# A change to a kernel

A Trainium2 kernel in Tile. Each change is traced through the code before it is run; then its result is given, and at the end why.

## The reference

~~~python
import numpy as np
import jax
import jax.numpy as jnp
def _softmax(x, axis=-1):
    return jax.nn.softmax(x, axis=axis)
def _gelu(x):
    return jax.nn.gelu(x, approximate=True)
def _silu(x):
    return jax.nn.silu(x)
def _sigmoid(x):
    return jax.nn.sigmoid(x)
def _layernorm(x, axis=-1, eps=1e-05):
    m = jnp.mean(x, axis=axis, keepdims=True)
    v = jnp.var(x, axis=axis, keepdims=True)
    return (x - m) / jnp.sqrt(v + eps)
def _scatter_add(tgt, idx, src, axis=0):
    return tgt.at[idx].add(src)
def _segment_sum(src, seg, n):
    return jax.ops.segment_sum(src, seg, n)
kernel_name = 'mk_recurrent_d1_jaxref_r8_1856e0'
def setup_inputs(seed: int=0):
    np.random.seed(seed)
    _w = jnp.asarray
    def _L0_attn_setup():
        import math
        import jax, jax.numpy as jnp
        import numpy as np
        N_HEADS = 32
        ALIBI_BIAS_MAX = 8
        def _alibi_slopes(n_heads, alibi_bias_max=8):
            _n = 2 ** math.ceil(math.log2(n_heads))
            m = jnp.arange(1, _n + 1, dtype=jnp.float32) * (alibi_bias_max / _n)
            slopes = 1.0 / jnp.power(2.0, m)
            if _n != n_heads:
                slopes = jnp.concatenate([slopes[1::2], slopes[::2]])[:n_heads]
            return slopes
        key = jax.random.key(seed)
        k1, k2, k3 = jax.random.split(key, 3)
        B, S, D = (1, 256, 512)
        x = jax.random.normal(k1, (B, S, D), dtype=jnp.float32)
        w_qkv = jax.random.normal(k2, (3 * D, D), dtype=jnp.float32) * 0.02
        b_qkv = jnp.zeros((3 * D,), dtype=jnp.float32)
        w_out = jax.random.normal(k3, (D, D), dtype=jnp.float32) * 0.02
        b_out = jnp.zeros((D,), dtype=jnp.float32)
        return {'x': x, 'w_qkv': w_qkv, 'b_qkv': b_qkv, 'w_out': w_out, 'b_out': b_out}
    _L0_attn_in = _L0_attn_setup()
    def _L0_ffn_setup():
        import jax, jax.numpy as jnp
        import numpy as np
        _TRIPLES = [(1, 2, 3), (1, 4, 5), (1, 7, 6), (2, 4, 6), (2, 5, 7), (3, 4, 7), (3, 6, 5)]
        def _oct_struct():
            S = np.zeros((8, 8, 8), np.float32)
            S[0, 0, 0] = 1.0
            for i in range(1, 8):
                S[0, i, i] = 1.0
                S[i, 0, i] = 1.0
                S[i, i, 0] = -1.0
            for a, b, c in _TRIPLES:
                for x, y, z in ((a, b, c), (b, c, a), (c, a, b)):
                    S[x, y, z] = 1.0
                    S[y, x, z] = -1.0
            return jnp.asarray(S)
        S_OCT = _oct_struct()
        N_EMBD = 512
        HIDDEN = 1366
        def ternary_dequant(W):
            scale = jnp.mean(jnp.abs(W))
            Wq = scale * jnp.clip(jnp.round(W / scale), -1.0, 1.0)
            return W + jax.lax.stop_gradient(Wq - W)
        def oct_ternary_linear(xp, W):
            Wq = ternary_dequant(W)
            M = jnp.einsum('jik,jod->koid', S_OCT, Wq)
            return jnp.einsum('...id,koid->...ko', xp, M)
        key = jax.random.key(seed)
        k1, k2, k3, k4 = jax.random.split(key, 4)
        B, T = (2, 256)
        d8, h8 = (N_EMBD // 8, HIDDEN // 8)
        std_in = 1.0 / np.sqrt(N_EMBD)
        std_h = 1.0 / np.sqrt(HIDDEN)
        return {'x': jax.random.normal(k1, (B, T, N_EMBD), jnp.float32), 'w_gate': jax.random.normal(k2, (8, h8, d8), jnp.float32) * std_in, 'w_up': jax.random.normal(k3, (8, h8, d8), jnp.float32) * std_in, 'w_down': jax.random.normal(k4, (8, d8, h8), jnp.float32) * std_h}
    _L0_ffn_in = _L0_ffn_setup()
    _d = {'L0_attn_x': _L0_attn_in['x'], 'L0_attn_w_qkv': _L0_attn_in['w_qkv'], 'L0_attn_b_qkv': _L0_attn_in['b_qkv'], 'L0_attn_w_out': _L0_attn_in['w_out'], 'L0_attn_b_out': _L0_attn_in['b_out'], 'L0_ffn_w_gate': _L0_ffn_in['w_gate'], 'L0_ffn_w_up': _L0_ffn_in['w_up'], 'L0_ffn_w_down': _L0_ffn_in['w_down']}
    _x0 = _d['L0_attn_x']
    _d['L0_attn_x'] = jax.random.normal(jax.random.fold_in(jax.random.key(seed), 1), (2, 1024, 512), dtype=_x0.dtype)
    del _x0
    return _d
def reference(L0_attn_x, L0_attn_w_qkv, L0_attn_b_qkv, L0_attn_w_out, L0_attn_b_out, L0_ffn_w_gate, L0_ffn_w_up, L0_ffn_w_down):
    def _L0_attn_ref(x, w_qkv, b_qkv, w_out, b_out):
        import math
        import jax, jax.numpy as jnp
        import numpy as np
        N_HEADS = 32
        ALIBI_BIAS_MAX = 8
        def _alibi_slopes(n_heads, alibi_bias_max=8):
            _n = 2 ** math.ceil(math.log2(n_heads))
            m = jnp.arange(1, _n + 1, dtype=jnp.float32) * (alibi_bias_max / _n)
            slopes = 1.0 / jnp.power(2.0, m)
            if _n != n_heads:
                slopes = jnp.concatenate([slopes[1::2], slopes[::2]])[:n_heads]
            return slopes
        B, S, D = x.shape
        H = N_HEADS
        hd = D // H
        qkv = jnp.einsum('bsd,od->bso', x, w_qkv) + b_qkv
        q, k, v = jnp.split(qkv, 3, axis=-1)
        q = q.reshape(B, S, H, hd)
        k = k.reshape(B, S, H, hd)
        v = v.reshape(B, S, H, hd)
        scale = 1.0 / math.sqrt(hd)
        scores = jnp.einsum('bqhd,bkhd->bhqk', q, k) * scale
        slopes = _alibi_slopes(H, ALIBI_BIAS_MAX)
        positions = jnp.arange(1 - S, 1, dtype=jnp.float32)
        alibi = slopes[:, None] * positions[None, :]
        scores = scores + alibi[None, :, None, :]
        causal = jnp.arange(S)[:, None] >= jnp.arange(S)[None, :]
        scores = jnp.where(causal[None, None, :, :], scores, jnp.float32(-1000000000.0))
        attn = jax.nn.softmax(scores, axis=-1)
        out = jnp.einsum('bhqk,bkhd->bqhd', attn, v).reshape(B, S, D)
        return jnp.einsum('bsd,od->bso', out, w_out) + b_out
    def _L0_ffn_ref(x, w_gate, w_up, w_down):
        import jax, jax.numpy as jnp
        import numpy as np
        _TRIPLES = [(1, 2, 3), (1, 4, 5), (1, 7, 6), (2, 4, 6), (2, 5, 7), (3, 4, 7), (3, 6, 5)]
        def _oct_struct():
            S = np.zeros((8, 8, 8), np.float32)
            S[0, 0, 0] = 1.0
            for i in range(1, 8):
                S[0, i, i] = 1.0
                S[i, 0, i] = 1.0
                S[i, i, 0] = -1.0
            for a, b, c in _TRIPLES:
                for x, y, z in ((a, b, c), (b, c, a), (c, a, b)):
                    S[x, y, z] = 1.0
                    S[y, x, z] = -1.0
            return jnp.asarray(S)
        S_OCT = _oct_struct()
        N_EMBD = 512
        HIDDEN = 1366
        def ternary_dequant(W):
            scale = jnp.mean(jnp.abs(W))
            Wq = scale * jnp.clip(jnp.round(W / scale), -1.0, 1.0)
            return W + jax.lax.stop_gradient(Wq - W)
        def oct_ternary_linear(xp, W):
            Wq = ternary_dequant(W)
            M = jnp.einsum('jik,jod->koid', S_OCT, Wq)
            return jnp.einsum('...id,koid->...ko', xp, M)
        B, T, D = x.shape
        xp = x.reshape(B, T, 8, D // 8)
        gate = oct_ternary_linear(xp, w_gate).reshape(B, T, -1)
        up = oct_ternary_linear(xp, w_up).reshape(B, T, -1)
        h = jax.nn.silu(gate) * up
        hp = h.reshape(B, T, 8, h.shape[-1] // 8)
        out = oct_ternary_linear(hp, w_down).reshape(B, T, D)
        return out
    x = L0_attn_x
    xn = _layernorm(x, axis=-1)
    s = _L0_attn_ref(xn, L0_attn_w_qkv, L0_attn_b_qkv, L0_attn_w_out, L0_attn_b_out)
    g = _silu(_L0_ffn_ref(xn, L0_ffn_w_gate, L0_ffn_w_up, L0_ffn_w_down))
    x = x + s * g
    return x
_drawn_inputs = setup_inputs
def setup_inputs(seed=0):
    import zlib
    import numpy as np
    out = dict(_drawn_inputs(seed))
    spreads = {'L0_attn_b_qkv': (0.0, 0.8), 'L0_attn_b_out': (0.0, 0.8)}
    factors = {'L0_attn_w_qkv': 8.0,
     'L0_attn_w_out': 8.0,
     'L0_ffn_w_gate': 5.778,
     'L0_ffn_w_up': 5.581,
     'L0_ffn_w_down': 5.571}
    for name, (base, spread) in spreads.items():
        noise = np.random.default_rng([zlib.crc32(name.encode()), seed]).standard_normal(out[name].shape)
        drawn = base * np.exp(spread * noise) if base else spread * noise
        out[name] = jnp.asarray(drawn.astype(out[name].dtype))
    for name, factor in factors.items():
        out[name] = (out[name] * factor).astype(out[name].dtype)
    return out
~~~

## The kernel

This version passes the check below. Parts that the changes do not touch are left out, as marked.

~~~python
from contextlib import ExitStack
import numpy as np
import concourse.bass as bass
import concourse.tile as tile
from concourse import mybir
from concourse.masks import make_identity
from concourse._compat import with_exitstack
F32 = mybir.dt.float32
F32R = mybir.dt.float32r
BF16 = mybir.dt.bfloat16
AF = mybir.ActivationFunctionType
ALU = mybir.AluOpType
AX = mybir.AxisListType
PSUM = bass.MemoryType.PSUM
DRAM = bass.MemoryType.DRAM
P = 128
B, S, D = 2, 1024, 512
NT = B * S
H, HD = 32, 16
NG = H // 4
KD = D // P
C8, H8 = D // 8, 170
HID = 8 * H8
NM = (HID + P - 1) // P
EPS = 1e-5
# ... lines 26 to 31 stand in the diff
    for i in range(1, 8):
        s[0, i, i] = 1.0
        s[i, 0, i] = 1.0
        s[i, i, 0] = -1.0
    for a, b, c in _TRIPLES:
        for x, y, z in ((a, b, c), (b, c, a), (c, a, b)):
# ... lines 38 to 40 left out
    for (j, i, k), sign in s.items():
        assert (i, k) not in terms
        terms[i, k] = (j, sign)
# ... lines 44 to 74 left out
):
    nc = tc.nc
    held = [True]
    act_, dve_, pool_, sp_ = (
        InOrder(tc, engine, held) for engine in (nc.scalar, nc.vector, nc.gpsimd, nc.sync)
    )
    def pe(ins):
        return tc.keep_in_program_order(ins)
# ... lines 83 to 85 left out
    const = ctx.enter_context(tc.tile_pool(name="const", bufs=1))
    dram = ctx.enter_context(tc.tile_pool(name="dram", bufs=1, space=DRAM))
    spill = ctx.enter_context(tc.tile_pool(name="spill", bufs=2, space=DRAM))
    aw = ctx.enter_context(tc.tile_pool(name="aw", bufs=1))
    wqp = ctx.enter_context(tc.tile_pool(name="wqp", bufs=1))
    stg = ctx.enter_context(tc.tile_pool(name="stg", bufs=2))
    vp = ctx.enter_context(tc.tile_pool(name="vp", bufs=2))
    pp = ctx.enter_context(tc.tile_pool(name="pp", bufs=3))
    op = ctx.enter_context(tc.tile_pool(name="op", bufs=2))
    wk = ctx.enter_context(tc.tile_pool(name="wk", bufs=2))
    ps_e = ctx.enter_context(tc.tile_pool(name="ps_e", bufs=3, space=PSUM))
    ps_x = ctx.enter_context(tc.tile_pool(name="ps_x", bufs=2, space=PSUM))
    ps_o = ctx.enter_context(tc.tile_pool(name="ps_o", bufs=1, space=PSUM))
    ps_m = ctx.enter_context(tc.tile_pool(name="ps_m", bufs=2, space=PSUM))
    ident = const.tile([P, P], F32, name="ident")
    make_identity(nc, ident)
    eps = const.tile([P, 1], F32, name="eps")
    dve_.memset(eps, EPS)
    ones = const.tile([64, P], F32, name="ones")
    dve_.memset(ones, 1.0)
    xnT = const.tile([P, KD, NT], F32, name="xnT")
# ... lines 107 to 112 stand in the diff
    def load_wq(gp, eng):
        t = wqp.tile([P, 2, KD, 2, 4, 32], F32, tag="wqr", name=f"wqr_{gp[0]}_{gp[1]}")
        for n in range(2):
            eng.dma_start(
                out=t[:, n].rearrange("p k w h e -> p (k w h e)"), in_=wqk[2 * gp[1] + n]
            )
        wq_raw[gp] = t
    def compact_wq(gp):
        t = wq_raw.pop(gp)
        w = wqp.tile([P, KD, 2, P], F32, tag="wq", name=f"wq_{gp[0]}_{gp[1]}")
        for n in range(2):
            for k in range(KD):
                pool_.tensor_copy(
                    w[:, k, :, n * 64 : (n + 1) * 64].rearrange("p w (h d) -> p w h d", d=HD),
                    t[:, n, k, :, :, 0:HD],
                )
        wq_tiles[gp] = w
    q_ring, k_ring = [], []
    def add_ring(pool, qs, ks):
        for n in range(qs):
# ... lines 133 to 144 stand in the diff
        sp_.dma_start(
            out=w,
            in_=wv.rearrange("(k p) n -> p k n", p=P)[:, :, n % 2 * 256 : n % 2 * 256 + 256],
        )
        wv_tiles[n] = w
    bqk_sb = aw.tile([P, 2, NP], F32, name="bqk_sb")
    bv_sb = aw.tile([P, D], F32, name="bv_sb")
    mask = aw.tile([P, 512], F32, name="mask")
    bo_sb = aw.tile([P, D], F32, name="bo_sb")
    scale = {n: aw.tile([P, 3], F32, name=f"sc_{n}") for n in "gud"}
    early = ctx.enter_context(tc.tile_pool(name="early", bufs=1))
    wop = ctx.enter_context(tc.tile_pool(name="wop", bufs=1))
    wo_sb = []
    x_tiles = {}
    def load_x(t, eng):
        tag = ("ot", "ot", "oT", "oT", "y", "y", "posb", "scr")[t if t < 8 else 2 + t % 4]
        xt = wk.tile([P, D], F32, tag=tag, name=f"xt_{t}", bufs=1 if t in (6, 7) else 2)
        eng.dma_start(out=xt, in_=x[t * P : (t + 1) * P, :])
        x_tiles[t] = xt
    warm = wk.tile([64, 1], F32, tag="rs1", name="warm")
    act_.activation(warm, ones[:, 0:1], AF.Sqrt)
    for t in range(8):
        load_x(t, sp_)
    load_wq((0, 0), act_)
    load_wv(0)
    for n in range(2):
        for i in range(4):
            sp_.dma_start(
                out=bqk_sb[n * 64 + i * HD : n * 64 + (i + 1) * HD, :, :],
                in_=bqk[i * 32 : i * 32 + HD, :].rearrange(
                    "d (w g n) -> d w g n", w=2, n=2
                )[:, :, :, n],
            )
    al_sb = stg.tile([P, S], F32, tag="st", name="al_sb")[0:H, :]
# ... lines 179 to 184 stand in the diff
    def measure(t, n):
        if t % n == 0:
            moments[t // n * n] = wk.tile([P, n, 2], F32, tag=f"mv{n}", name=f"mv_{t}")
        mv = moments[t // n * n]
        st = wk.tile([P, 6], F32, tag="lst", name=f"lst_{t}")
        dve_.bn_stats(st, x_tiles[t])
        dve_.bn_aggr(mv[:, t % n, :], st)
    def root(t, n):
        mv = moments[t]
        sd = wk.tile([P, n], F32, tag=f"sd{n}", name=f"sd_{t}")
        act_.activation(sd, mv[:, :, 1], AF.Sqrt, bias=eps)
        rs = wk.tile([P, n], F32, tag=f"rs{n}", name=f"rs_{t}")
        dve_.reciprocal(rs, sd)
        nb = wk.tile([P, n], F32, tag=f"nb{n}", name=f"nb_{t}")
        dve_.scalar_tensor_tensor(nb, mv[:, :, 0], -1.0, rs, ALU.mult, ALU.mult)
        moments[t] = rs, nb
    def normal(t, n):
        rs, nb = moments[t // n * n]
        i = t % n
        xt = x_tiles.pop(t)
        act_.activation(
# ... lines 206 to 225 stand in the diff
        for n, term in (("i", lambda r, c: TERMS[r, c][1]), ("d", lambda r, c: TERMS[c, r][1])):
            pool_.memset(sgn[n], 1.0)
            for row in range(8):
                for col in range(8):
                    if term(row, col) < 0:
                        lo = (row % 2) * 64
                        pool_.memset(sgn[n][lo : lo + 64, row // 2, col : col + 1], -1.0)
    w_tiles = {}
    def load_weight(src, name, eng):
        home, tag = (pp, "p") if name == "g" else (vp, "v")
# ... lines 236 to 242 left out
    def ternary_sum(name):
        w = w_tiles[name][0:64].rearrange("p j o -> p (j o)")
        part = wk.tile([64, 1], F32, tag="wsum", name=f"wsum_{name}")
        dve_.tensor_reduce(part, w, AX.X, ALU.add, apply_absolute_value=True)
        w_tiles[name, "sum"] = part
    def ternary_total(name):
        tot = ps_m.tile([P, 512], F32, tag="m", name=f"tot_{name}")
        part = w_tiles.pop((name, "sum"))
# ... lines 251 to 253 left out
        dve_.tensor_scalar_mul(sc[:, 0:1], tot[:, 0:1], n)
        dve_.tensor_scalar_mul(sc[:, 1:2], sc[:, 0:1], 0.5)
        dve_.tensor_scalar_mul(sc[:, 2:3], sc[:, 0:1], -0.5)
    def ternary_signs(name):
# ... lines 258 to 260 left out
        dve_.tensor_scalar(q, w, sc[:, 2:3], None, ALU.is_lt)
        dve_.scalar_tensor_tensor(w, w, sc[:, 1:2], q, ALU.is_gt, ALU.subtract)
    def keep_signs(n, name):
        sp_.dma_start(
# ... lines 265 to 267 left out
    def expand_down(kp, half):
        if half == 0:
            nat[kp] = wop.tile([P, 8, H8], F32, tag="wo", name=f"m_d_{kp}")
        for k in range(4 * half, 4 * half + 4):
            act_.activation(
# ... lines 273 to 319 left out
    def v_items(b, hh):
        box = {}
        def product(kt, c):
            if (b, hh) not in v_tiles:
                begin_v(b, hh)
            if c == 0:
                box[kt] = ps_m.tile([P, 512], F32, tag="m", name=f"pv_{b}_{hh}_{kt}")
            ps = box[kt]
# ... lines 328 to 352 left out
    def qk_items(b, gp):
        box = {}
        def product(which, c, kt):
            if (which, c, kt) == (0, 0, 0):
                if (b, gp) not in wq_tiles:
                    compact_wq((b, gp))
                parts[b, gp] = [
                    spill.tile([2, P, S], F32, tag=f"sp{w}", name=f"sp_{b}_{gp}_{w}")
                    for w in range(2)
                ]
            if kt == 0:
                box["ps"] = ps_m.tile([P, 512], F32, tag="m", name=f"pqk_{b}_{gp}_{which}_{c}")
            ps = box["ps"]
            pe(
                nc.tensor.matmul(
                    ps,
                    lhsT=wq_tiles[b, gp][:, kt, which, :],
                    rhs=xnT[:, kt, b * S + c * 512 : b * S + (c + 1) * 512],
                    start=(kt == 0),
                    stop=(kt == KD - 1),
# ... lines 373 to 375 left out
            if (which, c, kt) == (1, n > 1, KD - 1) and n < B * NP:
                load_wq((n // NP, n % NP), act_)
            if kt < KD - 1:
                return
            bias = bqk_sb[:, which, gp : gp + 1]
            st = stg.tile([P, 2, 512], F32R, tag="st", name=f"st_{b}_{gp}_{which}_{c}")
            act_.activation(st[:, 0, :], ps, AF.Identity, bias=bias)
            dve_.scalar_tensor_tensor(
                st[:, 1, :], ps, bias, st[:, 0, :].bitcast(F32), ALU.add, ALU.subtract
            )
            sp_.dma_start(
# ... lines 387 to 391 left out
        return [
            (858, lambda w=w, c=c, kt=kt: product(w, c, kt), "qk" if kt == KD - 1 else None)
            for w in range(2)
            for c in range(2)
            for kt in range(KD)
        ]
    def heads(t, l, g, first, n):
        lo = (g % 2) * 64
        return t[l, lo : lo + 64, first : first + n].rearrange("(h d) n -> d h n", d=HD)
    def fill_k(b, g, half):
        k = k_of(b, g, half)
        for r in range(4):
            sp_.dma_start(
                out=k[r * HD : (r + 1) * HD].bitcast(F32),
                in_=heads(parts[b, g // 2][1], r % 2, g, half * 512, 512),
            )
        sp_.dma_start(
# ... lines 409 to 414 stand in the diff
            sp_.dma_start(
                out=q[r * HD : (r + 1) * HD].bitcast(F32),
                in_=heads(parts[b, g // 2][0], r // 2, g, half * 512, 512),
            )
    def max_items(b, g, qc):
        tiles = {}
        def begin():
            for name in ("left", "mx")[1 - qc :]:
                tiles[name] = wk.tile([P, 4, 4], F32, tag=name, name=f"{name}_{b}_{g}_{qc}")
        def products(tl, first, count, c, n):
            ps = ps_x.tile([P, 512], F32, tag="x", name=f"s1_{b}_{g}_{4 * qc + tl}_{c}_{first}")
            for j in range(count):
                pe(
                    nc.tensor.matmul(
                        ps[:, j * n : (j + 1) * n],
                        lhsT=q_of(b, g, qc)[0 : NR - 2, first + j, tl * P : (tl + 1) * P],
                        rhs=k_of(b, g, c)[0 : NR - 2, first + j, :n],
                        start=True,
                        stop=True,
                    )
                )
            return ps[:, 0 : count * n].rearrange("p (h n) -> p h n", n=n)
        def left(tl, i):
# ... lines 438 to 444 stand in the diff
            n = (tl + 1) * P
            ps = products(tl, first, count, qc, n)
            block = ps[:, :, tl * P : n]
            dve_.tensor_tensor(
                block,
                block,
                mask[:, 384:512].rearrange("p (h n) -> p h n", h=1).to_broadcast([P, count, P]),
# ... lines 452 to 458 stand in the diff
            if qc:
                for i in range(4):
                    items.append((1, 512, False, lambda tl=tl, i=i: left(tl, i)))
            count = (4, 2, 1, 1)[tl]
            for i in range(0, 4, count):
                items.append(
                    (
                        count,
                        (tl + 1) * P,
                        True,
                        lambda tl=tl, i=i, count=count: diagonal(tl, i, count),
                    )
                )
        return items, tiles
    def split_max(b, g, qc, tiles):
# ... lines 474 to 500 stand in the diff
        d = 4 * qc
        return [((kt, 0, 512),) for kt in range(d)] + [
            ((d, 0, 512),),
            ((d + 1, 0, 384), (d + 3, 384, 128)),
            ((d + 2, 0, 256),),
        ]
    def banks_of(qc):
        found = []
        for n, cell in enumerate(cells_of(qc)):
            if cell[0][2] == 256:
                for i in (0, 2):
                    found.append((n, i, [(cell[0][0], i + j, 256 * j, 256) for j in range(2)]))
            else:
                for i in range(4):
                    found.append((n, i, [(kt, i, c0, w) for kt, c0, w in cell]))
        return found
    def exp_step(b, g, qc, n, i, pieces):
        q = q_of(b, g, qc)
        if i == 0:
            p_tiles[b, g, qc, n] = pp.tile(
                [P, 4, 512], F32, tag="p", name=f"p_{b}_{g}_{qc}_{n}"
            )
        ps = ps_e.tile([P, 512], F32, tag="e", name=f"s2_{b}_{g}_{qc}_{n}_{i}")
        for kt, h, c0, w in pieces:
            pe(
                nc.tensor.matmul(
                    ps[:, c0 : c0 + w],
# ... lines 528 to 549 stand in the diff
            po_tiles[b, g, qc] = ps_o.tile([P, 512], F32, tag="po", name=f"po_{b}_{g}_{qc}")
        po = po_tiles[b, g, qc]
        v = v_tiles[b, g // 4]
        p = p_tiles.pop((b, g, qc, n)).rearrange("p h n -> p (h n)")
        part = 256 if n == last else 512
        for kt, c0, w in cell:
            for i in range(4):
                h = (g % 4) * 4 + i
                pe(
                    nc.tensor.matmul(
                        po[32 * i : 32 * i + 32, 512 - w : 512],
                        lhsT=v[:, kt, h * VC : h * VC + 32],
# ... lines 562 to 566 left out
        if n == last:
            posb = wk.tile([P, 512], F32, tag="posb", name=f"posb_{b}_{g}_{qc}", bufs=1)
            act_.copy(posb, po)
            po_tiles[b, g, qc] = posb
    def normalise(b, g, qc):
        posb = po_tiles.pop((b, g, qc))
        o = op.tile([P, 4, 64], F32, tag="o", name=f"o_{b}_{g}_{qc}")
        pt = ps_m.tile([P, 4, 4, 32], F32, tag="m", name=f"pt_{b}_{g}_{qc}")
        for tl in range(4):
            pe(
                nc.tensor.transpose(
                    pt[:, tl, :, :].rearrange("p h e -> p (h e)"),
                    posb[:, tl * P : (tl + 1) * P],
                    ident,
                )
            )
        rl = wk.tile([P, 4, 4, 1], F32, tag="rl", name=f"rl_{b}_{g}_{qc}")
        dve_.reciprocal(rl, pt[:, :, :, HD : HD + 1])
        dve_.tensor_tensor(
            o.rearrange("p t (h d) -> p t h d", d=HD),
            pt[:, :, :, 0:HD],
            rl.to_broadcast([P, 4, 4, HD]),
            ALU.mult,
        )
        n = b * (S // P) + 4 * qc
        sp_.dma_start(
            out=att[n : n + 4, :, g * 64 : (g + 1) * 64].rearrange("t p n -> p t n"), in_=o
        )
    def out_items(b, qc):
        turned, fetched, box = {}, {}, {}
        def fetch(t):
            ot = wk.tile([P, D], F32, tag="ot", name=f"ot_{b}_{t}")
            sp_.dma_start(out=ot, in_=att[b * (S // P) + t])
# ... lines 600 to 615 left out
        def product(t, c):
            n = b * (S // P) + t
            if c == 0:
                box["now"] = ps_m.tile([P, 512], F32, tag="m", name=f"pout_{n}")
            ps = box["now"]
# ... lines 621 to 634 left out
        def first():
# ... lines 636 to 652 left out
    units = [(b, g, qc) for b in range(B) for g in range(NG) for qc in range(2)]
# ... lines 654 to 658 left out
    for _, _, qc in units:
# ... lines 660 to 670 left out
    def add(items, first, last, ok):
        first, last = max(first, -1), max(last, -1)
# ... lines 673 to 678 left out
    E, V, M = [0], [0], [0]
# ... lines 680 to 685 left out
    for b in range(B):
# ... lines 687 to 708 left out
        for n, qc in enumerate((0, 1) if b + 1 < B else (1, 0)):
            u = (b + 1) * 2 * NG + n
            first, last = (u - 1, u) if b + 1 == B else (u + 8 + 4 * n, u + 12 + 4 * n)
# ... lines 712 to 750 left out
    def load_later(w, name):
        later(
            lambda: load_weight(w, name, act_),
            lambda: set_known(("l", name), now[0] + 9000),
# ... lines 755 to 757 left out
    def weight(name):
        later(
            lambda: ternary_sum(name),
            lambda: set_known(("s", name), run_dve(now[0], 1600)),
# ... lines 762 to 764 left out
        later(
            lambda: ternary_signs(name),
            lambda: set_known(("w", name), run_dve(now[0] + 200, 3000)),
        )
    def spread(kp, half):
        later(
            lambda: expand_down(kp, half),
            lambda: set_known(
                ("e", kp), run_act(max(now[0], known["w", "d"]), 1300)
            ),
        )
    def more_tokens(t0):
        for t in range(t0, t0 + 4):
            later(
                lambda t=t: measure(t, 4),
                lambda t=t: set_known(("m", t), run_dve(max(now[0], known["x"]), 900)),
# ... lines 781 to 783 left out
        later(
            lambda: root(t0, 4),
            lambda: run_dve(run_act(known["m", t0 + 3], 2800), 350),
        )
        for t in range(t0, t0 + 4):
            begin[0] += 0.3
            later(
                lambda t=t: normal(t, 4),
                lambda t=t: set_known(("n", t), run_act(now[0], 720)),
            )
            later(lambda t=t: norm_item(t), None, ("n", t), 436, "t")
    def load_wo():
        wo_sb.append(wop.tile([P, KD, D], F32, tag="wo", name="wo_sb"))
        pool_.dma_start(out=bo_sb, in_=bo.partition_broadcast(P))
        pool_.dma_start(out=wo_sb[0], in_=wo.rearrange("(k p) n -> p k n", p=P))
    idle = ps_e.tile([P, 512], F32, tag="e", name="idle")
    for n in range(20):
        pe(nc.tensor.matmul(idle[:, 0:P], lhsT=ones, rhs=ones, start=True, stop=True))
    qk, vs = qk_items(0, 0), v_items(0, 0)
    def tokens(t):
        measure(t, 1)
        root(t, 1)
# ... lines 806 to 812 stand in the diff
    load_weight(wg, "g", pool_)
    known.update({("n", t): 7500 + 1600 * t for t in range(8)})
    known.update({("l", "g"): 40000})
    tokens(0)
    tokens(1)
# ... lines 818 to 837 left out
    later(lambda: keep_signs(1, "u"), lambda: set_known(("k", "d"), max(now[0], known["w", "u"]) + 9000))
# ... lines 839 to 848 left out
    for t0 in (8, 12):
        begin[0] = 3 if t0 == 8 else 5.4
        later(
            lambda t0=t0: [load_x(t, sp_) for t in range(t0, t0 + 4)],
            lambda: set_known("x", now[0] + 9000),
        )
        begin[0] += 0.4
        more_tokens(t0)
    begin[0] = 10
    later(load_wo)
    side = [(d, ok or (lambda: True), it) for d, ok, it in lead_in + side]
    done_qk = [0]
# ... lines 861 to 889 stand in the diff
    def run_act(t, cost):
        act[0] = max(act[0], t) + cost
        return act[0]
    def run_dve(t, cost):
        dve[0] = max(dve[0], t) + cost
        return dve[0]
    qk_done = []
    def try_fill():
        n, part = divmod(fills[0], 4)
        if n >= B * NG or len(qk_done) <= (n // 2 + 1 if n > 1 else part // 2):
# ... lines 900 to 904 left out
        link[0] = max(now[0], link[0], qk_done[n // 2 + 1 if n > 1 else part // 2]) + 4500
        fill_at.append(link[0] + 2500)
    def try_fetch():
        for n, k in enumerate(fetches):
            if k in fetched or k not in stored or stored[k] > now[0]:
                continue
            if turned_out[0] == 4 * n:
                fetches[k]()
                fetched[k] = now[0] + 6000
    def next_max(pos):
        if M[0] == len(maxs):
            return []
        u, n, count, heads_in, cost, diagonal, emit = maxs[M[0]]
        fill = 4 * (u // 2) + 1 + 2 * units[u][2]
        if fills[0] <= fill or n == 0 and u >= 2 and u - 2 not in placed:
            return []
        def go():
            emit()
            M[0] += 1
            run_pe("R", ready, heads_in * max(cost * 0.417 + 18, 108))
            end = run_dve(
                now[0] + 150,
                heads_in * cost * 1.04 + 70 + (heads_in * 135 + 70) * diagonal,
            )
            take(x_free)[0] = end + 60
            if n == count - 1:
                split_max(*units[u], mtiles[u])
                turns.append((u, run_dve(end, 500) + 100))
        mpos = at[u] + (at[u + 1] - at[u]) * n / count
        lead = size[1] + size[0] * 0.6
        ready = max(fill_at[fill], min(x_free))
        return [(ready, 4 if mpos < pos + lead else 5.5, 0, go)]
    def next_exp():
        if E[0] == len(exps):
            return []
        u, n, i, pieces = exps[E[0]]
        diagonal = n >= 4 * units[u][2]
        if u not in placed or V[0] < cells_at[u] + n - 2:
            return []
# ... lines 944 to 963 stand in the diff
            u, t = turns[0]
# ... lines 965 to 973 stand in the diff
            u, t = norms[0]
            def go(u=u):
                norms.pop(0)
                normalise(*units[u])
                run_pe("F", t2, 436)
                take(m_free)[0] = run_dve(now[0] + 150, 600)
                stored[units[u]] = m_free[0] + 5000
            t2 = max(t, min(m_free))
            found.append((t2, 2, 0, go))
        return [f for f in found if f[0] < HELD]
    def next_value():
        if V[0] == len(vals) or V[0] not in p_ready or not V[0] and S_[0] < head_v:
            return []
        u, n, cell = vals[V[0]]
        last = 4 * units[u][2] + 2
        def go():
            value_step(*units[u], n, cell)
            V[0] += 1
            run_pe("V", ready, sum(w * 1.668 + 40 for _, _, w in cell))
            if n == last:
                o_free[0] = run_act(now[0] + 200, 500)
                norms.append((u, o_free[0] + 100))
        ready = max(p_ready[V[0]], o_free[0] if n == 0 else 0)
        if n % 2 == 0 and n < last and V[0] + 2 >= E_cell():
            ready = max(ready, p_ready.get(V[0] + 1, HELD) - 800)
        return [(ready, 0, 0, go)] if ready < HELD else []
    def E_cell():
        if E[0] == len(exps):
            return 0
        u, n, i, _ = exps[E[0]]
        return cells_at[u] + n
    def next_side(pos):
# ... lines 1006 to 1010 left out
        def go():
            emit()
            S_[0] += 1
            if cost:
                run_pe("F", ready, cost)
            if what == "none":
                return
            if HELD not in m_free:
                take(m_free)[0] = HELD
            if what is None:
                return
            if what == "v":
                end = run_dve(now[0] + 150, 350)
            elif what == "qk":
                end = run_dve(run_act(now[0] + 150, 600), 700)
                done_qk[0] += 1
                if done_qk[0] == 2 or done_qk[0] % 4 == 0:
                    qk_done.append(end + 4000)
            elif what == "t":
                end = run_act(now[0] + 150, 500)
            else:
                end = run_dve(now[0] + 150, 600)
            m_free[m_free.index(HELD)] = end + 60
        ready = 0 if HELD in m_free or not cost else min(m_free)
        for k in need:
            ready = max(ready, known[k] + 100)
        return [(ready, 3 if pos >= due else 7, cost, go)]
    def next_behind(pos):
        if not behind or behind[0][5] > pos:
            return []
        emit, model, need, cost, what, _ = behind[0]
        def go():
            behind.pop(0)
# ... lines 1044 to 1048 left out
            run_pe("F", ready, cost)
            if what == "t":
                take(m_free)[0] = run_act(now[0] + 150, 500)
        ready = known.get(need, 0) + 100
        if cost:
            ready = max(ready, 0 if what == "none" and HELD in m_free else min(m_free))
        return [(ready, 0.5 if not cost else 4.5, 0, go)] if ready < HELD else []
    def step():
        pos = at[NU + 1]
        if E[0] < len(exps):
            pos = at[exps[E[0]][0]] + 512 * (E[0] - banks_at[exps[E[0]][0]])
        def soon(found):
            return [f for f in found if f[0] <= now[0] + SOON and f[1] < 7]
        scores = next_max(pos) + next_exp()
# ... lines 1063 to 1074 stand in the diff
        if soon(rest) and (left[0] > 0 or not soon(scores)):
            left[0] -= rest[0][2]
            rest[0][3]()
            return True
        left[0] = RUN
        found = soon(scores) or scores + rest
# ... lines 1081 to 1085 left out
    def fetch_signs():
        w_again.append(wqp.tile([P, 8, H8], F32, tag="wqr", name="w_again_0"))
        w_again.append(vp.tile([P, 8, H8], F32, tag="v", name="w_again_1"))
        for n, w in enumerate(w_again):
            pairs = signs_dram[n].rearrange("p (j s o) -> p j s o", s=2, o=H8)
            swapped = w[64:128].rearrange("p (j s) o -> p j s o", s=2)
            sp_.dma_start(out=w[0:64].rearrange("p j o -> p (j o)"), in_=signs_dram[n])
            for m in range(2):
                sp_.dma_start(out=swapped[:, :, m, :], in_=pairs[:, :, 1 - m, :])
    left = [RUN]
    while E[0] < len(exps) or V[0] < len(vals) or S_[0] < len(side) or norms or behind:
# ... lines 1097 to 1100 left out
        if not step():
            now[0] += 500
            assert now[0] < 1e8
    held.clear()
    fw = []
    for t in [
# ... lines 1107 to 1109 left out
        q_ring[3],
        k_ring[1],
        q_ring[2],
        k_ring[0],
        vp.tile([P, 4, 3 * P], F32R, tag="v", name="fw_7"),
    ] + [pp.tile([P, 4, 512], F32R, tag="p", name=f"fw_{n}") for n in (8, 9, 10)]:
        t = t.rearrange("p h n -> p (h n)")[:, 0 : 12 * P]
        fw.append(t.rearrange("p (s n) -> p s n", n=P))
    halves, downs = {}, {}
    def split(tb):
        src = xnT[:, :, tb * 512 : (tb + 1) * 512]
        if tb % 2 == 0:
            xh, xl = q_ring[0], q_ring[1]
# ... lines 1123 to 1134 left out
        sp_.dma_start(out=fw[mt][:fs, 8:12, :].bitcast(F32), in_=mw[mt, 0:fs])
    def expand_in(mt):
        fs = min(P, HID - mt * P)
        for n in range(2):
            for kt in range(KD):
                f = 0
                while f < fs:
# ... lines 1142 to 1145 left out
                    sign = sgn["i"][:, kt, k : k + 1]
# ... lines 1147 to 1155 left out
        for n0, ps in ((0, pg), (4, pu)):
# ... lines 1157 to 1211 left out
    def load_rest(tb):
        s_tiles[:] = [bv_sb, mask] + [
            wk.tile([P, D], F32, tag=tag, name=f"s_{tag}_{tb}", bufs=1) for tag in ("scr", "posb")
# ... lines 1215 to 1228 left out
    for n, (tb, mt) in enumerate(work):
# ... lines 1230 to 1240 left out
        if n >= 2:
            while last_outs:
                _, emit, kind = last_outs.pop(0)
# ... lines 1244 to 1291 left out
def kernel(**inputs):
# ... lines 1293 to 1296 left out
    for name, v in _layout(inputs).items():
        v = np.ascontiguousarray(v)
        arrays[f"in_{name}_dram"] = v
        args.append(
            nc.dram_tensor(
# ... lines 1302 to 1304 left out
    args.append(nc.dram_tensor("out_0_dram", (NT, D), F32, kind="ExternalOutput").ap())
# ... lines 1306 to 1309 left out
~~~

## The check

Each version is built for the chip and then run in the instruction-level simulator with its race detector on. The run must end, and the outputs must be finite and agree with the reference within bounds. A version can fail by a data race, a semaphore race, a deadlock, NaN or inf, wrong values, a read of memory that it has not written, or a refusal by the build. The simulator fills memory that was never written with NaN and refuses most reads of bytes that still belong to an earlier tile. Tile gives a tile its slot at its first write; tiles of one tag take their slots in the order in which the code first writes them, while other ready work may be reordered; a deadlock over slots is found when the kernel is built.

## Change 1, to the kernel above

~~~diff
--- before.py
+++ after.py
@@ -26,6 +26,7 @@
 BIG = 1e30
 ROW_M, ROW_A = 16, 17
 NR = 128
+NS = 16
 _TRIPLES = [(1, 2, 3), (1, 4, 5), (1, 7, 6), (2, 4, 6), (2, 5, 7), (3, 4, 7), (3, 6, 5)]
 def octonion_terms():
     s = {(0, 0, 0): 1.0}
@@ -107,6 +108,7 @@
     att = dram.tile([TT, P, D], F32, name="att")
     proj = dram.tile([TT, P, D], F32, name="proj")
     al_dram = dram.tile([2, H, S], F32, name="al_dram")
+    steps_dram = dram.tile([NS, S], F32, name="steps_dram")
     signs_dram = dram.tile([2, 64, HID], F32, name="signs_dram")
     mw = dram.tile([NM, P, 4, P], F32, name="mw")
     wq_raw, wq_tiles = {}, {}
@@ -133,12 +135,43 @@
             q = pool.tile([P, 4, 512], F32R, name=f"q_stack{len(q_ring)}")
             pool_.memset(q[64:128].bitcast(F32), 0.0)
             pool_.memset(q[64:66].bitcast(F32), 1.0)
+            half = len(q_ring) % 2
+            pool_.dma_start(
+                out=q[66 : 66 + NS].bitcast(F32),
+                in_=steps[:, 1, half * 512 : half * 512 + 512]
+                .rearrange("j (h n) -> j h n", h=1)
+                .to_broadcast([NS, 4, 512]),
+            )
             q_ring.append(q)
         for n in range(ks):
             k = pool.tile([P, 4, 512], F32R, name=f"k_stack{len(k_ring)}")
             eng = dve_ if len(k_ring) < 2 else pool_
             eng.memset(k[64:128].bitcast(F32), -1.0)
             k_ring.append(k)
+    steps = pp.tile([P, 2, S], F32, tag="p", name="steps")[0:NS]
+    def make_steps():
+        pool_.memset(steps[:, 0], -(2.0**100))
+        for sign, base in ((1, 0), (-1, S // NS - 1)):
+            pool_.affine_select(
+                out=steps[:, 0],
+                in_=steps[:, 0],
+                pattern=[[sign, S]],
+                compare_op=ALU.is_ge,
+                fill=0.0,
+                base=base,
+                channel_multiplier=-sign * (S // NS),
+            )
+        pool_.memset(steps[:, 1], 1.0)
+        pool_.affine_select(
+            out=steps[:, 1],
+            in_=steps[:, 1],
+            pattern=[[-1, S]],
+            compare_op=ALU.is_ge,
+            fill=0.0,
+            base=-1,
+            channel_multiplier=S // NS,
+        )
+        pool_.dma_start(out=steps_dram, in_=steps[:, 0])
     wv_tiles = {}
     def load_wv(n):
         w = wqp.tile([P, KD, D // 2], F32, tag="wv", name=f"wv_{n}")
@@ -179,6 +212,7 @@
     pool_.dma_start(out=al_sb, in_=calibi)
     pool_.dma_start(out=mask, in_=cmask)
     pool_.dma_start(out=bv_sb, in_=bv.partition_broadcast(P))
+    make_steps()
     add_ring(early, 1, 2)
     xn_tiles = {}
     moments = {}
@@ -206,20 +240,6 @@
             xt, xt, AF.Identity, bias=nb[:, i : i + 1], scale=rs[:, i : i + 1]
         )
         xn_tiles[t] = xt
-    ident16 = aw.tile([P, P], BF16, name="ident16")
-    mask16 = aw.tile([P, 2, P], BF16, name="mask16")
-    def make_mask():
-        make_identity(nc, ident16)
-        pool_.memset(mask16, 0.0)
-        pool_.affine_select(
-            out=mask16,
-            in_=mask16,
-            pattern=[[0, 2], [1, P]],
-            compare_op=ALU.is_ge,
-            fill=-BIG,
-            base=0,
-            channel_multiplier=-1,
-        )
     assert all(j == i ^ k for (i, k), (j, _) in TERMS.items())
     sgn = {n: const.tile([P, 4, 8], F32, name=f"sgn_{n}") for n in "id"}
     def make_signs():
@@ -409,6 +429,12 @@
             out=k[64:66].bitcast(F32),
             in_=al_dram[:, 4 * g : 4 * g + 4, half * 512 : half * 512 + 512],
         )
+        sp_.dma_start(
+            out=k[66 : 66 + NS].bitcast(F32),
+            in_=steps_dram[:, half * 512 : half * 512 + 512]
+            .rearrange("j (h n) -> j h n", h=1)
+            .to_broadcast([NS, 4, 512]),
+        )
     def fill_q(b, g, half):
         q = q_of(b, g, half)
         for r in range(4):
@@ -438,7 +464,7 @@
             if (tl, i) == (0, 0):
                 begin()
             ps = products(tl, i, 1, 0, 512)
-            dve_.tensor_reduce(tiles["left"][:, tl, i : i + 1], ps, AX.X, ALU.max)
+            dve_.tensor_reduce(tiles["left"][:, i, tl : tl + 1], ps, AX.X, ALU.max)
         def diagonal(tl, first, count):
             if (qc, tl, first) == (0, 0, 0):
                 begin()
@@ -452,7 +478,7 @@
                 ALU.add,
             )
             dve_.tensor_reduce(
-                tiles["mx"][:, tl, first : first + count], ps, AX.X, ALU.max
+                tiles["mx"][:, first : first + count, tl], ps, AX.X, ALU.max
             )
         items = []
         for tl in range(4):
@@ -474,27 +500,20 @@
         mx = tiles["mx"]
         if qc:
             dve_.tensor_tensor(mx, mx, tiles["left"], ALU.max)
-        rm = wk.tile([P, 4, 2, 4], F32, tag="rm", name=f"rm_{b}_{g}_{qc}")
+        rm = wk.tile([P, 2, 4, 4], F32, tag="rm", name=f"rm_{b}_{g}_{qc}")
         tiles["rm"] = rm
-        dve_.tensor_copy(rm[:, :, 0, :].bitcast(F32R), mx)
-        dve_.tensor_tensor(rm[:, :, 1, :], mx, rm[:, :, 0, :], ALU.subtract)
+        dve_.tensor_copy(rm[:, 0].bitcast(F32R), mx)
+        dve_.tensor_tensor(rm[:, 1], mx, rm[:, 0], ALU.subtract)
     def place_max(b, g, qc, tiles):
         q = q_of(b, g, qc)
         ps = ps_m.tile([P, 512], F32, tag="m", name=f"pm_{b}_{g}_{qc}")
-        for tl in range(4):
-            pe(
-                nc.tensor.transpose(
-                    ps[0:8, tl * P : (tl + 1) * P],
-                    tiles["rm"][:, tl].rearrange("p l h -> p (l h)"),
-                    ident,
-                )
-            )
-        mr = wk.tile([8, 512], F32R, tag="mr", name=f"mr_{b}_{g}_{qc}", bufs=1)
-        act_.copy(mr, ps[0:8, :])
+        pe(nc.tensor.transpose(ps[0:32, 0:P], tiles["rm"].rearrange("p l h t -> p (l h t)"), ident))
+        mr = wk.tile([32, P], F32R, tag="mr", name=f"mr_{b}_{g}_{qc}", bufs=1)
+        act_.copy(mr, ps[0:32, 0:P])
         for n in range(2):
             pool_.dma_start(
                 out=q[NR - 2 + n : NR - 1 + n].bitcast(F32),
-                in_=mr[4 * n : 4 * n + 4, :].bitcast(F32),
+                in_=mr[16 * n : 16 * n + 16, :].bitcast(F32),
             )
     p_tiles, po_tiles = {}, {}
     def cells_of(qc):
@@ -528,22 +547,29 @@
                     lhsT=k_of(b, g, kt // 4)[0:NR, h, kt % 4 * P : (kt % 4 + 1) * P],
                     rhs=q[0:NR, h, 512 - w : 512],
                     start=(c0 == 0),
-                    stop=(kt < 4 * qc),
+                    stop=True,
                 )
             )
         return ps
-    def mask_step(ps, pieces):
-        if len(pieces) == 1:
-            out, rhs = ps[:, 0:P], mask16[:, 0, :]
-        else:
-            step = pieces[1][2]
-            out = ps.rearrange("p (c n) -> p c n", n=P)[:, 0 :: step // P, :]
-            rhs = mask16
-        pe(nc.tensor.matmul(out, lhsT=ident16, rhs=rhs, start=False, stop=True))
     def exp_of(b, g, qc, n, i, ps):
         p = p_tiles[b, g, qc, n].rearrange("p h n -> p (h n)")
         c = i * 512 if n < 4 * qc + 2 else i * 256
         act_.activation(p[:, c : c + 512], ps, AF.Exp, scale=0.25)
+    def cut(b, g, qc, n):
+        p = p_tiles[b, g, qc, n].rearrange("p h n -> p (h n)")
+        width = 256 if n == 4 * qc + 2 else 512
+        pieces = p[:, 0 : 4 * width].rearrange("p (h n) -> p h n", n=width)
+        for c in (0, 384) if n == 4 * qc + 1 else (0,):
+            block = pieces[:, :, c : c + P]
+            pool_.affine_select(
+                out=block,
+                in_=block,
+                pattern=[[0, 4], [1, P]],
+                compare_op=ALU.is_ge,
+                fill=0.0,
+                base=0,
+                channel_multiplier=-1,
+            )
     def value_step(b, g, qc, n, cell):
         last = 4 * qc + 2
         if n == 0:
@@ -806,7 +832,6 @@
         normal(t, 1)
     def norm_of(t):
         put([(436, lambda: norm_item(t), "t", ("n", t))])
-    make_mask()
     compact_wq((0, 0))
     add_ring(early, 1, 0)
     make_signs()
@@ -861,29 +886,23 @@
     SWITCH = {
         ("R", "V"): 95,
         ("F", "V"): 95,
-        ("B", "V"): 95,
         ("V", "R"): 200,
         ("V", "F"): 100,
-        ("V", "B"): 95,
-        ("R", "B"): 60,
-        ("F", "B"): 95,
-        ("B", "R"): 105,
-        ("B", "F"): 50,
     }
     SOON = 80
     RUN = 1800
     HELD = 1e12
     now, kind = [0.0], ["F"]
-    act, dve = [0.0], [0.0]
+    act, dve, pool = [0.0], [0.0], [0.0]
     e_free, x_free, m_free = [0.0] * 3, [0.0] * 2, [0.0] * 2
     o_free = [0.0]
     p_ready, placed, fill_at = {}, {}, []
     link = [0.0]
-    turns, norms, masks = [], [], []
+    turns, norms = [], []
     S_ = [0]
-    def take(pool):
-        pool.sort()
-        return pool
+    def take(frees):
+        frees.sort()
+        return frees
     def run_pe(k, ready, cost):
         now[0] = max(ready, now[0] + SWITCH.get((kind[0], k), 0)) + cost
         kind[0] = k
@@ -944,20 +963,19 @@
         def after(ps):
             exp_of(*units[u], n, i, ps)
             end = run_act(now[0] + 150, 510)
-            e_free[e_free.index(HELD)] = end + 60
+            take(e_free)[0] = end + 60
             if i == (3 if len(pieces) == 1 or pieces[0][3] == 384 else 2):
+                if diagonal:
+                    cut(*units[u], n)
+                    end = pool[0] = max(pool[0], end + 60) + (1300 if n % 4 == 1 else 650)
                 p_ready[cells_at[u] + n] = end + 60
         def go():
             ps = exp_step(*units[u], n, i, pieces)
             E[0] += 1
             run_pe("R", ready, sum(max(w * 0.417 + 18, 108) for _, _, _, w in pieces))
-            take(e_free)[0] = HELD
-            if diagonal:
-                masks.append((ps, pieces, after))
-            else:
-                after(ps)
+            after(ps)
         ready = max(placed[u] if n == 0 and i == 0 else 0, min(e_free))
-        return [(ready, 5, 0, go)] if ready < HELD else []
+        return [(ready, 5, 0, go)]
     def next_turn():
         found = []
         if turns:
@@ -965,9 +983,10 @@
             def go(u=u):
                 turns.pop(0)
                 place_max(*units[u], mtiles[u])
-                run_pe("F", ready, 436)
-                take(m_free)[0] = run_act(now[0] + 150, 500)
-                placed[u] = m_free[0] + 3500
+                run_pe("F", ready, 109)
+                take(m_free)[0] = run_act(now[0] + 150, 200)
+                pool[0] = max(pool[0], m_free[0]) + 1000
+                placed[u] = pool[0] + 2500
             ready = max(t, min(m_free))
             found.append((ready, 1, 0, go))
         if norms:
@@ -1063,12 +1082,6 @@
         scores.sort(key=lambda f: (max(f[0], now[0] + SOON), f[1]))
         if kind[0] == "R" and soon(scores):
             scores[0][3]()
-            return True
-        if masks:
-            ps, pieces, after = masks.pop(0)
-            mask_step(ps, pieces)
-            run_pe("B", 0, 55 * len(pieces) + 5)
-            after(ps)
             return True
         rest = next_value() + next_turn() + next_side(pos) + next_behind(pos)
         rest.sort(key=lambda f: (max(f[0], now[0] + SOON), f[1]))
~~~

### Trace

1. The diff in order.
 - `NS = 16` is new.
 - `steps_dram` [16, 1024] is new in DRAM.
 - `add_ring` gains a DMA into `q[66:82]`.
 - `steps`, pool `pp`, tag "p", is new, with `make_steps`. It is called before the first `add_ring`.
 - `ident16`, `mask16`, `make_mask` and `mask_step` go.
 - `fill_k` gains a DMA into `k[66:82]`.
 - `left`, `mx` and `rm` change from tile-major to head-major order.
 - `place_max` does one transpose in place of four; `mr` becomes [32, 128].
 - `exp_step` sets `stop=True`; `cut` is new on GpSimd.
 - The emission model loses `masks`, kind "B" and `HELD` for `e_free`, and gains `pool`.

2. Step rows. `steps[:, 0]` starts at -2^100. The first select keeps n - 64j >= 0, the second keeps 63 - n + 64j >= 0, so row j is -2^100 on keys 64j..64j+63 and 0 elsewhere. `steps[:, 1]` keeps 64j - 1 - n >= 0, so row j is 1 for queries n < 64j. For j=0 no query is marked; for j=1, queries 0..63; for j=15, queries 0..959. The product sum adds -2^100 exactly when the key's block of 64 lies after the query's block. Both values are powers of two, so F32R keeps them. Keys that are later but in the same block stay unmasked in the scores.

3. Who writes rows 66..81 before a read? For q: memset 64:128, then the broadcast DMA from `steps[:, 1]`, with `half = len(q_ring) % 2`: rings 0, 1, 2, 3 get halves 0, 1, 0, 1. The body of `q_of` is left out, so the match of ring parity to half is not visible; two halves per group and four rings are consistent with it. For k: memset -1, then `fill_k` overwrites 66..81 from `steps_dram`, which `make_steps` stores. Tile orders these accesses. A repeated source is allowed; the Trainium skill's DMA page forbids repeats only in a destination. Rows 82..125 multiply q=0 by k=-1. Closed.

4. Slots of tag "p". `steps` is [P, 2, 1024] F32, 8 KiB, equal to [P, 4, 512]. It is first written in `make_steps`, before `load_weight(wg, "g", pool_)`, so it takes slot one, g slot two, the first `p` slot three. The second `p` needs a slot of the tag released; that of `steps` comes free after its last `add_ring` read. Can that read come too late? Two calls are printed ahead of the main loop. The calls that make `q_ring[2]` and `q_ring[3]` are left out; if they precede the loop, no cycle arises. The printed lines show none. SBUF otherwise shrinks: `ident16` and `mask16` leave, `mr` goes from 2048 to 512 bytes per partition.

5. Max layout. `tiles["mx"][:, first:first+count, tl]` is [P, count], the shape that reducing `p h n` on X gives. `left` uses [:, i, tl:tl+1], also head-major. `rm` is l, h, t, so the transpose of [128, 32] gives row 16l + 4h + t of 128 queries. `mr[16n:16n+16]` in row order runs h*512 + t*128 + query, which is the order of `q[126+n]` as [1, 4, 512]. The shapes differ but both hold 2048 elements; the earlier form paired [4, 512] with [1, 4, 512]. Output `ps[0:32, 0:P]` is fp32 in one bank. ScalarE reads those 32 rows, all written. Closed.

6. PSUM flags. For cell ((d+1,0,384),(d+3,384,128)), piece one has start=True and piece two start=False on other columns. The PSUM page says the first clears the bank's bits and a later matmul without the flag overwrites where they are clear, and that `last_mm` has no observable effect. So `stop=True` on both is harmless, and each column is written once per use.

7. `cut` geometry. n = d: width 512, c=0, queries 0..127 against key tile d. n = d+1: c=0 is queries 128..255 against d+1, c=384 is queries 384..511 against d+3. n = d+2: width 256, heads at h*256, matching `i * 256` in `exp_of`. Keep needs query - key >= 0. Every diagonal block is covered. Operands are SBUF fp32, so GpSimd, which has no PSUM access, is legal here.

8. Order of `cut`. It is emitted after the last bank's `exp_of` (i=3, or i=2 for the 256 cell), and `p_ready` is set afterwards; `next_value` requires `V[0] in p_ready`. So program order is exp, cut, value matmul, and Tile supplies the waits for both dependencies. The denominator comes out of the same `p`, so it sees zeros.

9. Is the exponential of the unmasked same-block keys finite? The subtracted maximum covers causal keys only. q and k have spread about 0.16*sqrt(512) = 3.6, so a scaled score has spread about 13. ALiBi rises with the key: slope 0.84 for head 0, up to +53 at 63 keys ahead. fp32 exp overflows near 88.7. For query 0, whose maximum is one score, the difference at key 63 has mean 53 and spread about 18.5, so 88.7 is about 1.9 spreads away. Over two sequences and the steep heads an overflow is conceivable, roughly an even chance.

10. What follows from such an inf? The element lies strictly above the diagonal, and `cut` selects `fill=0.0` there rather than multiplying, so no inf reaches the PE or the sum. The damage would only be an inf in `p` between exp and cut, and it would fail only if intermediate values are held to finiteness. The stated condition is on outputs. Left as the open risk.

11. Model leftovers. `masks` disappears from `step` and `next_exp`; the loop condition printed does not use it. `e_free` no longer holds `HELD`, so dropping that test is consistent. `take(frees)` avoids confusion with the new list `pool`; `add_ring`'s own parameter is separate. `place_max` DMAs and `cut` share GpSimd in program order, each depending only on earlier emitted work. Closed.

12. Weighing. Layout, order, bank flags and slots close on printed lines. The riskiest new access is the value matmul's read of `p` over keys masked only by `cut`; `p_ready` being set after `cut` closes it. The remaining exposure is a transient overflow in exp, which the select discards, then the unseen late `add_ring` calls. The forecast is a pass, with E next.

Verdict before the run: it passes the check (chance of passing: 60 in 100).

### Result

The version produced NaN or inf.

~~~text
NonfiniteError: dt.float32@s2_0_0_0_0_0_693_set:[[512, 128], [1, 512]]_acted has 78 nonfinite elements, 0.1190185546875%
~~~

## Trying a fix

Step 9 found it. `s2_0_0_0_0_0` is head 0, key tile 0, and 78 nonfinite of 128 x 512 are `_acted` values, before `cut`. Unmasked same-block scores in diagonal cells need a ceiling before `Exp`; one in `after` serves every diagonal bank and leaves the Pool cut standing.

~~~diff
--- before.py
+++ after.py
@@ -962,4 +962,6 @@
             return []
         def after(ps):
+            if diagonal:
+                dve_.tensor_scalar(ps, ps, 128.0, None, ALU.min)
             exp_of(*units[u], n, i, ps)
             end = run_act(now[0] + 150, 510)
~~~

With the ceiling of 128 and scale 0.25, `Exp` gives at most exp(32), about 8e13, which is finite. Causal scores lie at or below about zero after the maximum is subtracted, so they pass unchanged, and `cut` zeroes the rest. All 512 columns are written before VectorE reads them. No tile is added and the emission order stays. The risks are the immediate form of `tensor_scalar` and a later fault hidden by this one. Chance of passing: 85 in 100.

The patched version stopped with an error in the simulator.

~~~text
RuntimeError: I-719: start=False matmul into s2_0_0_0_1_0_717 outside an open accumulation group in that PSUM bank (none started, already stopped, or the data belongs to another group): missing start=True?
~~~

### A second try, on top of the first

The run gets past the first bank's overflow, and another fault now shows that the first had hidden; the ceiling stays. `s2_0_0_0_1_0` is batch 0, head group 0, `qc` 0, cell 1, bank 0. `cells_of(0)` gives that cell pieces (1, 0, 384) and (3, 384, 128). Piece one has `start=True`, and change 1 made its `stop` True as well, so its group is closed. Piece two, at `c0` 384, has `start=False` and finds no open group. Before, `stop=(kt < 4 * qc)` was False and `mask_step` closed the group. The 256-wide pair has the same slip. Each matmul is now complete by itself and accumulates onto nothing, so each needs its own start, as in `products`. The Trainium skill's PSUM page says that a start clears bits, not data, so piece one's columns survive.

~~~diff
--- before.py
+++ after.py
@@ -547,5 +547,5 @@
                     lhsT=k_of(b, g, kt // 4)[0:NR, h, kt % 4 * P : (kt % 4 + 1) * P],
                     rhs=q[0:NR, h, 512 - w : 512],
-                    start=(c0 == 0),
+                    start=True,
                     stop=True,
                 )
~~~

Every score matmul becomes a closed group of one over its own columns, the form that `products` already runs several times in one bank. The two pieces are disjoint, 384 + 128 or 256 + 256 columns, so nothing is overwritten or added. No tile, count or order changes. What remains is a third fault further on, in the Pool cut or the late ring fills, which no run has reached. Chance of passing: 85 in 100.

The patched version passed the check.

The run confirms the ceiling and the per-piece start together: the printed check passes, though the patched version was not run on a chip. The patch cures both faults for the check, and the step rows and the Pool `cut` stay. By the code and the pages the result on a chip would be the same without it, so its worth is that the check's conditions are met. It adds a VectorE instruction on each diagonal bank between its matmuls and `Exp`, which the emission model in `after` does not count. For the second fault, keeping `start=(c0 == 0)` and writing `stop=(c0 + w == 512)` in `exp_step` would leave one group open until the bank's last piece; this was not run.

## Why change 1 failed

Two rules decide the case, and both come from messages. A nonfinite intermediate fails, even where `fill=0.0` would discard it later. In the simulator, as the message puts it, a matmul with `start=False` such as the second piece here needs an accumulation group still open in its bank.

The step rows put -2^100 only on keys in a later block of 64, so key tile 0 holds 2 × 2016 = 4032 later pairs that reached `Exp` unmasked, while the subtracted maximum covers causal keys only. Before the change, `mask_step` added `fill=-BIG` to them in PSUM ahead of `after(ps)`, and its own `stop=True` ended the group.

A chip run is likely unharmed: `cut` replaces every such element before the value matmul, and the second piece overwrites columns whose bits the first start cleared.

On a chip. Only the checker objects to this; by the code and the pages no harm to the result on a chip follows (not run).

The trace in hindsight. Steps 9 and 10 reached the mechanism but left it as an open risk. Step 10 rested on "The stated condition is on outputs." That reading was too narrow: the check also lists "NaN or inf" among its failures without limiting it to outputs, and `exp_of` writes `p` before `cut` runs.

Step 9 also set the risk too low at "roughly an even chance". It worked one pair of query 0, at about 1.9 spreads, which is a tail near 3%. The first bank alone has 4032 unmasked same-block pairs, and other heads, blocks and the second sequence add more. Step 12 should have led with this exposure, and its claim that the bank flags close on printed lines was false for this check.

Step 6 was right about the chip's bits but called `stop=True` on both pieces "harmless". The second run refused it: the simulator follows open groups as well. Removing `mask_step` called for a new look at who opens and who ends each group, and `products` showed a form that passes.

Step 2's finding that same-block keys stay unmasked was right, and the patched version keeps it and bounds those scores.

To carry over. When a causal mask moves from before an exp to after it, bound the exp's argument for every key not yet masked against the fp32 limit. In this check an overflow fails even where a later select discards it. When the matmul that ended an accumulation group is removed, move the stop to the last matmul that remains in the group, or make each one that writes its own columns a group of its own; in this check a matmul with `start=False`, issued as here, must find its group still open.
